# A change to a kernel

A Trainium2 kernel in raw Bass. Each change is traced through the code before it is run; then its result is given, and at the end why.

## The inputs

From the reference program:

~~~python
kernel_name = 'mk_seq_preln_d1_jaxref_r8_5925ab'
_drawn_inputs = setup_inputs
def setup_inputs(seed: int=0):
    np.random.seed(seed)
    _w = jnp.asarray
    def _L0_attn_setup():
        import jax, jax.numpy as jnp
        import numpy as np
        DIM = 128
        HEADS = 16
        DIM_HEAD = 64
        INNER = HEADS * DIM_HEAD
        key = jax.random.key(seed)
        kx, kqkv, kwo, kbo = jax.random.split(key, 4)
        x = jax.random.normal(kx, (4, 256, DIM), dtype=jnp.float32)
        w_qkv = jax.random.normal(kqkv, (DIM, 3 * INNER), dtype=jnp.float32) * (1.0 / np.sqrt(DIM))
        w_out = jax.random.normal(kwo, (INNER, DIM), dtype=jnp.float32) * (1.0 / np.sqrt(INNER))
        b_out = jax.random.normal(kbo, (DIM,), dtype=jnp.float32) * 0.01
        return {'x': x, 'w_qkv': w_qkv, 'w_out': w_out, 'b_out': b_out}
    _L0_attn_in = _L0_attn_setup()
    def _L0_ffn_setup():
        import jax, jax.numpy as jnp
        import numpy as np
        BLOCK = 16
        _GRID = jnp.array([0.0, 0.5, 1.0, 1.5, 2.0, 3.0, 4.0, 6.0], dtype=jnp.float32)
        _MID = jnp.array([0.25, 0.75, 1.25, 1.75, 2.5, 3.5, 5.0], dtype=jnp.float32)
        def fp4_quant_dequant(x):
            shape = x.shape
            xb = x.reshape(shape[:-1] + (shape[-1] // BLOCK, BLOCK))
            scale = jnp.max(jnp.abs(xb), axis=-1, keepdims=True) / 6.0
            scale = jnp.maximum(scale, jnp.float32(1e-12))
            xn = xb / scale
            idx = jnp.searchsorted(_MID, jnp.abs(xn))
            q = _GRID[idx] * jnp.sign(xn) * scale
            return q.reshape(shape)
        def fp4_linear(x, w):
            xq = fp4_quant_dequant(x)
            wq = fp4_quant_dequant(w)
            return jnp.einsum('bsk,nk->bsn', xq, wq)
        key = jax.random.key(seed)
        k1, k2, k3, k4 = jax.random.split(key, 4)
        H, I = (128, 352)
        x = jax.random.normal(k1, (4, 512, H), dtype=jnp.float32)
        w_gate = jax.random.normal(k2, (I, H), dtype=jnp.float32) * 0.02
        w_up = jax.random.normal(k3, (I, H), dtype=jnp.float32) * 0.02
        w_down = jax.random.normal(k4, (H, I), dtype=jnp.float32) * 0.02
        return {'x': x, 'w_gate': w_gate, 'w_up': w_up, 'w_down': w_down}
    _L0_ffn_in = _L0_ffn_setup()
    _d = {'L0_attn_x': _L0_attn_in['x'], 'L0_attn_w_qkv': _L0_attn_in['w_qkv'], 'L0_attn_w_out': _L0_attn_in['w_out'], 'L0_attn_b_out': _L0_attn_in['b_out'], 'L0_ffn_w_gate': _L0_ffn_in['w_gate'], 'L0_ffn_w_up': _L0_ffn_in['w_up'], 'L0_ffn_w_down': _L0_ffn_in['w_down']}
    _x0 = _d['L0_attn_x']
    _d['L0_attn_x'] = jax.random.normal(jax.random.fold_in(jax.random.key(seed), 1), (1, 2048, 128), dtype=_x0.dtype)
    del _x0
    return _d
def setup_inputs(seed=0):
    import zlib
    import numpy as np
    out = dict(_drawn_inputs(seed))
    spreads = {}
    factors = {'L0_attn_b_out': 5.528,
     'L0_ffn_w_gate': 5.535,
     'L0_ffn_w_up': 5.282,
     'L0_ffn_w_down': 5.296}
    for name, (base, spread) in spreads.items():
        noise = np.random.default_rng([zlib.crc32(name.encode()), seed]).standard_normal(out[name].shape)
        drawn = base * np.exp(spread * noise) if base else spread * noise
        out[name] = jnp.asarray(drawn.astype(out[name].dtype))
    for name, factor in factors.items():
        out[name] = (out[name] * factor).astype(out[name].dtype)
    return out
~~~

## The kernel

This version passes the check below. Parts that the changes do not touch are left out, as marked.

~~~python
from contextlib import ExitStack
import numpy as np
import concourse.bass as bass
from concourse import mybir
F32 = mybir.dt.float32
F32R = mybir.dt.float32r
BF16 = mybir.dt.bfloat16
I32 = mybir.dt.int32
ACT = mybir.ActivationFunctionType
ALU = mybir.AluOpType
AX = mybir.AxisListType
P = 128
N = 2048
DIM = 128
# ... lines 15 to 21 left out
QC = 512
CHUNKS = N // QC
TQ = QC // P
STEPS = N // P
BODY = 2 * CHUNKS
UNITS = PAIRS * CHUNKS
ITERS = UNITS // BODY
PAIRS_MX = CHUNKS * TQ
SLOTS = 2 * PAIRS_MX
PAIRS_AT = [1, 1, 1, 1, 2, 1, 1, 1, 1, 2, 1, 1, 1, 1, 0, 0]
P_BUFS = 4
Q_BUFS = 4
# ... lines 34 to 53 stand in the diff
PE_ORDER = ([("T", 0), ("T", 1), ("gu", 0), ("gu", 1), ("proj", 0), ("T", 2)] + [("gu", k) for k in range(2, 12)]
            + [("T", 3), ("gu", 12), ("gu", 13), ("ht", 0), ("gu", 14), ("ht", 1), ("down", 0), ("gu", 15)]
            + [step for k in range(2, 16) for step in (("ht", k), ("down", k - 1))] + [("down", 15)])
ACT_ORDER = ([("T", 0), ("T", 1), ("silu", 0), ("silu", 1), ("T", 2), ("sign", 4), ("abs", 4)]
             + [("silu", k) for k in range(2, 6)] + [("sign", 5), ("silu", 6), ("abs", 5), ("silu", 7)]
             + [("silu", 8), ("silu", 9), ("sign", 6), ("silu", 10), ("abs", 6), ("silu", 11)]
             + [("T", 3), ("silu", 12), ("silu", 13), ("ht", 0), ("sign", 7), ("silu", 14), ("ht", 1), ("silu", 15)]
             + [("abs", 7), ("ht", 2), ("sign", 8), ("ht", 3), ("abs", 8)] + [("ht", k) for k in range(4, 16)])
POOL_ORDER = [("times", 3), ("over", 4), ("over", 5), ("times", 4), ("over", 6), ("times", 5), ("over", 7),
              ("times", 6), ("over", 8), ("times", 7), ("times", 8)]
# ... lines 64 to 70 stand in the diff
        uses |= WEIGHTS_AT.get(w, {})
    return dict(sorted(uses.items()))
def misc_no(it, w, name, last):
    order = [(v, n) for v in range(BODY) for n in misc_at(v, last).values()]
    if last:
        order += [(BODY, "den"), (BODY, "proj")]
    return it * (BODY * len(MISC_AT)) + order.index((w, name))
def misc_before(it, w, last):
    return it * (BODY * len(MISC_AT)) + sum(len(misc_at(v, last)) for v in range(w))
def kq_no(it, w, name, last):
    order = [(v, n) for v in range(BODY) for n in ("K", "Q") if not skipped(n, v, last)]
    return it * (BODY * 2) + PRO_KQ + order.index((w, name)) + 1
def block_kernel(nc, x_in, w_qkv, w_out, b_out, w_gate, w_up, w_down, out):
    ctx = ExitStack()
    with ctx:
        def sb(name, shape, dt=F32, stack=ctx):
            return stack.enter_context(nc.sbuf_tensor(name, shape, dt))
        def sem(name):
            return ctx.enter_context(nc.semaphore(name))
        y = sb("y", [P, N // P, DIM])
        xhat_hi = sb("xhat_hi", [P, N], F32R)
        xhat_lo = sb("xhat_lo", [P, N], F32R)
        ident = sb("ident", [P, P])
        ident_r = sb("ident_r", [P, P], F32R)
        wx = sb("wx", [P, WX])
        wgu_t = sb("wgu_t", [P, 2 * FF])
        wd_t = sb("wd_t", [P, 3, DIM])
        stats = sb("stats", [P, N // P, 6])
        mv = sb("mv", [P, N // P, 2])
        root = sb("root", [P, 3, N // P])
        amax = sb("amax", [P, TQ * FF // BLOCK])
# ... lines 102 to 116 stand in the diff
        mrow = [sb(f"mrow{i}", [P, QC], F32R, attn) for i in range(2)]
        ones_r = sb("ones_r", [P, P], F32R, attn)
        probs = sb("probs", [P, P_BUFS, 2, QC], F32, attn)
        acc_pool = sb("acc_pool", [P, 2, 2, QC], F32, attn)
        acc_dve = sb("acc_dve", [P, 2, 2, QC], F32, attn)
        o_raw = sb("o_raw", [P, 2, QC], F32, attn)
        o_norm = sb("o_norm", [P, QC], F32, attn)
        rden = sb("rden", [P, QC], F32, attn)
        ones = sb("ones", [P, DH], F32, attn)
        wqkv = sb("wqkv", [P, 3, P], F32, attn)
        wqkv_hi = [sb(f"wqkv_hi{i}", [P, 3, P], F32R, attn) for i in range(2)]
        wqkv_lo = [sb(f"wqkv_lo{i}", [P, 3, P], F32R, attn) for i in range(2)]
        wo = [sb(f"wo{i}", [P, DIM], F32, attn) for i in range(2)]
        bias = sb("bias", [P, DIM], F32, attn)
# ... lines 131 to 136 stand in the diff
        sign.append(sb("sign1", [P, NH], BF16))
        grid.append(sb("grid1", [P, NH], BF16))
        xq_t = sb("xq_t", [P, N])
        hh = sb("hh", [P, 2, NH])
        hq = sb("hq", [P, 2, NH])
        hq_t = sb("hq_t", [P, 2, 3, P])
        silu = sb("silu", [P, 2, FF])
        s_ps = ctx.enter_context(nc.psum_tensor("s_ps", [P, 2, 2, QC], F32))
        mx_ps = ctx.enter_context(nc.psum_tensor("mx_ps", [P, 2, QC], F32))
        o_ps = ctx.enter_context(nc.psum_tensor("o_ps", [P, QC], F32))
        misc_ps = ctx.enter_context(nc.psum_tensor("misc_ps", [P, QC], F32))
        banks = [s_ps[:, 0, 0, :], s_ps[:, 0, 1, :], s_ps[:, 1, 0, :], s_ps[:, 1, 1, :],
                 mx_ps[:, 0, :], mx_ps[:, 1, :], o_ps[:, :], misc_ps[:, :]]
# ... lines 150 to 154 left out
        wqkv_split = sem("wqkv_split")
        wo_loaded = [sem(f"wo_loaded{i}") for i in range(2)]
        const_ready = sem("const_ready")
        zeros_ready = sem("zeros_ready")
        wx_zeroed = sem("wx_zeroed")
        ident_r_ready = sem("ident_r_ready")
        xhat_ready = sem("xhat_ready")
# ... lines 162 to 167 stand in the diff
        pro_v = sem("pro_v")
        dve_step = sem("dve_step")
        pool_step = sem("pool_step")
        s_ready = sem("s_ready")
        p_ready = sem("p_ready")
        pv_done = sem("pv_done")
        pool_adds = sem("pool_adds")
# ... lines 175 to 178 left out
        misc_ready = sem("misc_ready")
        misc_free = sem("misc_free")
        hi_done = sem("hi_done")
# ... lines 182 to 205 left out
        def at(it, per_unit, w, plus=0):
            return it * (BODY * per_unit) + (w * per_unit + plus)
        def after(it, per_unit, w, plus=0):
            return at(it, per_unit, w, plus) + START
        def par(w):
            return (w // CHUNKS) % 2
# ... lines 212 to 232 left out
        def buf(n):
            return n % 2 if n >= EARLY else 0
        def before(n):
            return max((m for m in range(n) if buf(m) == buf(n)), default=None)
# ... lines 237 to 240 left out
        def _(sp):
# ... lines 242 to 249 left out
            def body(it, last):
                for w in range(BODY):
                    pair = it * 2 + w // CHUNKS
                    if w % CHUNKS == 0 and not (last and w >= CHUNKS):
                        sp.wait_ge(misc_ready, misc_no(it, w, "proj", last) + 1)
                        sp.dma_start(wo[1 - par(w)][:, :], w_out[bass.ds((pair + 1) * P, P), :]) \
                            .then_inc(wo_loaded[1 - par(w)], 16)
                    if w % CHUNKS == 1 and not last:
# ... lines 258 to 270 left out
        def _(pool):
# ... lines 272 to 276 left out
            in_turn(pool.memset(wx[64:P, 2 * DIM:3 * DIM], 0.0), wx_zeroed)
            in_turn(pool.memset(wx[64:P, 5 * DIM:6 * DIM], 0.0), wx_zeroed)
            for k, w in enumerate((w_gate, w_up)):
                pool.dma_start(wx[:, 3 * k * DIM:(3 * k + 2) * DIM].rearrange("p (t d) -> p t d", t=2),
                               w[0:2 * P, :].rearrange("(t p) d -> p t d", p=P)).then_inc(ffw_loaded, 16)
                pool.dma_start(wx[0:FF - 2 * P, (3 * k + 2) * DIM:(3 * k + 3) * DIM], w[2 * P:FF, :]) \
                    .then_inc(ffw_loaded, 16)
            pool.dma_start(wx[:, 6 * DIM:WX], w_down).then_inc(ffw_loaded, 16)
            in_turn(pool.memset(ident[:, :], 0.0), pool_step)
# ... lines 286 to 291 stand in the diff
            in_turn(pool.memset(o_raw[:, 1, :], 0.0), zeros_ready)
            in_turn(pool.memset(wo[1][:, :], 0.0), zeros_ready)
            pool.wait_ge(bias_loaded, 16)
            pool.wait_ge(xhat_ready, N // P)
            pool.tensor_tensor(y[:, :, :], y[:, :, :], bias[:, :].unsqueeze(1).to_broadcast([P, N // P, DIM]),
                               ALU.add).then_inc(biased, 1)
            pool.sem_inc(pool_adds, START)
            def over_scale(n):
# ... lines 300 to 304 left out
                pool.tensor_tensor(by_block(scaled[buf(n)][:, 0:width]), by_block(src),
                                   each_block(binv[:, n % 3, 0:nb], nb), ALU.mult).then_inc(f_div, 1)
            def times_scale(n):
# ... lines 308 to 313 left out
                pool.tensor_tensor(by_block(dst), by_block(grid[buf(n)][:, 0:width]),
                                   each_block(bscale[:, n % 3, 0:nb], nb), ALU.mult).then_inc(f_quant, 1)
            def body(it, last):
                for w in range(BODY):
                    acc = acc_pool[:, w % 2, :, :]
                    for j in range(1, POOL_TILES):
# ... lines 320 to 324 left out
                        first = probs[:, 0, :, :] if j == 1 else acc
                        pool.tensor_tensor(acc, first, probs[:, j % P_BUFS, :, :], ALU.add) \
                            .then_inc(pool_adds, 1)
                        if last and w > CHUNKS and j == 9:
                            times_scale(w - CHUNKS - 1)
                    if last and w >= CHUNKS:
                        over_scale(w - CHUNKS)
            with pool.Fori(0, ITERS - 1) as it:
                body(it, False)
            body(ITERS - 1, True)
            for what, n in POOL_ORDER:
                over_scale(n) if what == "over" else times_scale(n)
        @block.scalar
# ... lines 338 to 343 stand in the diff
                act.wait_ge(maxrow_mm, count)
                for h in range(2):
                    row = slice(DH * h, DH * h + 1)
                    ins = act.activation(mrow[buf][row, :], mx_ps[row, h, :], ACT.Copy)
                ins.then_inc(maxrow_ready, 1)
            def split_weights(i, loaded):
                act.wait_ge(wqkv_loaded, loaded)
                act.activation(wqkv_hi[i][:, :, :], wqkv[:, :, :], ACT.Copy).then_inc(wqkv_high, 1)
            act.wait_ge(const_ready, 2)
            act.activation(ident_r[:, :], ident[:, :], ACT.Copy).then_inc(ident_r_ready, 1)
            split_weights(0, 16)
# ... lines 355 to 364 stand in the diff
                else:
                    act.activation(v_quarter(vv[0], c), ps, ACT.Copy).then_inc(pro_v, 1)
                if (name, c) == ("K", 3):
                    split_weights(1, 32)
            act.wait_ge(zeros_ready, ZEROED)
            act.sem_inc(p_ready, START)
            act.sem_inc(o_copied, START)
            max_row(0, 1)
            def signs(n):
# ... lines 374 to 377 left out
                act.activation(sign[buf(n)][:, 0:width], src, ACT.Sign).then_inc(f_sign, 1)
            def sizes(n):
                width = quantised(n)[2]
                act.wait_ge(f_div, n + 1)
                act.activation(scaled[buf(n)][:, 0:width], scaled[buf(n)][:, 0:width], ACT.Abs, scale=BELOW) \
                    .then_inc(f_abs, 1)
            def weights_t(name):
                if name == "down":
                    for i, (_, rows) in enumerate(FF_TILES):
                        ins = act.activation(wd_t[0:rows, i, :], misc_ps[0:rows, i * DIM:(i + 1) * DIM], ACT.Copy)
                else:
                    at0 = 0 if name == "gate" else FF
                    ins = act.activation(wgu_t[:, at0:at0 + FF], misc_ps[:, 0:FF], ACT.Copy)
                ins.then_inc(misc_free, 1)
            def body(it, last):
                for w in range(BODY):
                    for j in range(STEPS):
# ... lines 395 to 397 left out
                        act.activation(probs[:, j % P_BUFS, :, :], s_ps[:, j % 2, :, :], ACT.Exp, scale=SCALE) \
                            .then_inc(p_ready, 1)
                        if last and j - 1 in WEIGHTS_AT.get(w, {}):
                            name = WEIGHTS_AT[w][j - 1]
                            act.wait_ge(misc_ready, misc_no(it, w, name, last) + 1)
                            weights_t(name)
                        if last and w > CHUNKS and j == 2:
                            signs(w - CHUNKS - 1)
                            sizes(w - CHUNKS - 1)
                        if w % CHUNKS == 2 and j == 2 and not last:
                            act.wait_ge(misc_ready, misc_no(it, w - 1, "Q", last) + 1)
                            split_weights(par(w), it * 32 + (w // CHUNKS + 3) * 16)
# ... lines 410 to 415 stand in the diff
                                .then_inc(misc_free, 1)
                        if j == Q_AT + 1 and not skipped("Q", w, last):
                            act.wait_ge(misc_ready, misc_no(it, w, "Q", last) + 1)
                            q_high((w + 2) % Q_BUFS, misc_ps[:, :]).then_inc(hi_done, 1)
                    if not (last and w == BODY - 1):
                        max_row((w + 1) % 2, at(it, 1, w, 2))
                    act.wait_ge(pv_done, at(it, STEPS, w, STEPS + P_BUFS))
                    act.wait_ge(o_normed, after(it, 1, w))
                    act.activation(o_raw[:, w % 2, :], o_ps[:, :], ACT.Copy).then_inc(o_copied, 1)
# ... lines 425 to 429 left out
            for what, n in ACT_ORDER:
                if what == "sign":
                    signs(n)
                elif what == "abs":
                    sizes(n)
                elif what == "T":
                    act.wait_ge(f_xt, n + 1)
                    act.activation(xq_t[:, n * NX:(n + 1) * NX], banks[4], ACT.Copy).then_inc(f_xt_copied, 1)
                elif what == "silu":
# ... lines 439 to 441 left out
                    act.activation(silu[:, n % 2, :], banks[2 * (n % 2)][:, 0:FF], ACT.Silu).then_inc(f_silu, 1)
                else:
# ... lines 444 to 446 left out
                    for i, (_, rows) in enumerate(FF_TILES):
                        ins = act.activation(hq_t[0:rows, n % 2, i, :],
                                             banks[5 + n % 2][0:rows, i * P:(i + 1) * P], ACT.Copy)
                    ins.then_inc(f_ht_copied, 1)
        @block.vector
        def _(dve):
            step = [0]
            def inc(ins):
                step[0] += 1
                ins.then_inc(dve_step, 1)
            def settle():
                dve.wait_ge(dve_step, step[0])
# ... lines 459 to 480 left out
            def normalised(tiles, dst, ready=None):
                settle()
                for i, t in enumerate(tiles):
                    ins = dve.tensor_scalar(dst[:, i * DIM:(i + 1) * DIM], y[:, t, :], mv[:, t, 0:1],
                                            root[:, 1, t:t + 1], ALU.subtract, ALU.mult)
# ... lines 486 to 489 left out
            def grid_step(n, k):
                width = quantised(n)[2]
                a, c, g = scaled[buf(n)][:, 0:width], split[buf(n)][:, 0:width], grid[buf(n)][:, 0:width]
# ... lines 493 to 495 left out
                elif k == 1:
                    settle()
                    inc(dve.tensor_tensor(a, c, a, ALU.subtract))
                elif k == 2:
# ... lines 500 to 502 left out
                    inc(dve.tensor_tensor(g, c, a, ALU.subtract))
                else:
                    settle()
                    dve.wait_ge(f_sign, n + 1)
                    dve.tensor_tensor(g, g, sign[buf(n)][:, 0:width], ALU.mult).then_inc(f_grid, 1)
# ... lines 508 to 521 left out
            def quant_x(g):
# ... lines 523 to 526 left out
                block_scales(QUANTS.index(("x", g)))
            def k_low(i, c, ps):
                cols = slice(c * QC, (c + 1) * QC)
                return dve.tensor_tensor(k_lo[i][:, cols], ps, k_hi[i][:, cols].bitcast(F32), ALU.subtract)
            def q_low(i, ps):
                return dve.tensor_tensor(q_lo[i][:, :], ps, q_hi[i][:, :].bitcast(F32), ALU.subtract)
            def max_slot(n, count):
                dve.wait_ge(mx_ready, count)
                dve.tensor_reduce(part_max[:, n:n + 1], mx_ps[:, n % 2, :], AX.X, ALU.max).then_inc(mx_free, 1)
            def neg_maximum(count):
                dve.wait_ge(mx_free, count)
                dve.tensor_reduce(neg_max[:, :], part_max[:, :].rearrange("p (k n) -> p n k", k=CHUNKS),
                                  AX.X, ALU.max, negate=True).then_inc(negmax_ready, 1)
            def invert(it, w, last, t):
                cols = slice(t * P, (t + 1) * P)
                dve.wait_ge(misc_ready, misc_no(it, w, "den", last) + 1)
                ins = dve.reciprocal(rden[:, cols], misc_ps[:, cols])
                if t == TQ - 1:
                    ins.then_inc(misc_free, 1)
            def normalise(it, w, last):
                dve.wait_ge(misc_free, misc_no(it, w, "den", last) + START + 1)
                dve.wait_ge(o_copied, after(it, 1, w))
                dve.tensor_tensor(o_norm[:, :], o_raw[:, (w - 1) % 2, :], rden[:, :], ALU.mult).then_inc(o_normed, 1)
            def add_projection(it, w, last):
                c = (w - 1) % CHUNKS
                yc = y[:, c * TQ:(c + 1) * TQ, :]
                dve.wait_ge(misc_ready, misc_no(it, w, "proj", last) + 1)
                dve.tensor_tensor(yc, yc, misc_ps[:, :].rearrange("p (t d) -> p t d", t=TQ), ALU.add) \
                    .then_inc(misc_free, 1)
            def split_weights(i, count):
                dve.wait_ge(wqkv_high, count)
                dve.tensor_tensor(wqkv_lo[i][:, :, :], wqkv[:, :, :], wqkv_hi[i][:, :, :].bitcast(F32), ALU.subtract) \
# ... lines 559 to 561 left out
            moments(range(N // P))
            inverse_root(range(N // P))
            normalised(range(N // P), xhat, xhat_ready)
            split_weights(0, 1)
            for g in range(CHUNKS):
                cols = slice(g * QC, (g + 1) * QC)
                dve.wait_ge(xt_high, g + 1)
                dve.tensor_tensor(xhat_lo[:, cols], banks[g], xhat_hi[:, cols].bitcast(F32), ALU.subtract) \
                    .then_inc(xt_split, 1)
# ... lines 571 to 584 stand in the diff
            dve.memset(acc_dve[:, 1, 1, :], 1.0).then_inc(dve_adds, DVE_ADDS)
            dve.wait_ge(biased, 1)
            def body(it, last):
                for w in range(BODY):
                    ahead = not (last and w == BODY - 1)
                    sums = acc_dve[:, w % 2, :, :]
                    for j in range(STEPS):
                        pairs = range(sum(PAIRS_AT[:j]), sum(PAIRS_AT[:j + 1])) if ahead else []
                        for n in pairs[:1]:
                            max_slot(2 * n, at(it, PAIRS_MX, w + 1, n + 1))
                            max_slot(2 * n + 1, at(it, PAIRS_MX, w + 1, n + 1))
                        if j == 14 and ahead:
                            neg_maximum(at(it, SLOTS, w + 2))
                        if DEN_AT <= j < DEN_AT + TQ:
                            invert(it, w, last, j - DEN_AT)
                        if j == DEN_AT + TQ:
                            normalise(it, w, last)
                        if j == Q_AT + 2 and not skipped("Q", w, last):
                            dve.wait_ge(hi_done, kq_no(it, w, "Q", last))
                            q_low((w + 2) % Q_BUFS, misc_ps[:, :]).then_inc(misc_free, 1)
                        if j == K_AT + 2 and not skipped("K", w, last):
                            dve.wait_ge(hi_done, kq_no(it, w, "K", last))
                            k_low(1 - par(w), w % CHUNKS, misc_ps[:, :]).then_inc(misc_free, 1)
                        if j == PROJ_AT:
                            add_projection(it, w, last)
                        for n in pairs[1:]:
                            max_slot(2 * n, at(it, PAIRS_MX, w + 1, n + 1))
                            max_slot(2 * n + 1, at(it, PAIRS_MX, w + 1, n + 1))
                        if w % CHUNKS == 2 and j == 3 and not last:
                            split_weights(par(w), it * 2 + w // CHUNKS + 3)
                        if last and w == CHUNKS and j == PROJ_AT + 3:
                            dve.wait_ge(ffw_loaded, 80)
                            block_scales(0)
                        if last and w > CHUNKS:
                            tiles = range((w - CHUNKS - 1) * TQ, (w - CHUNKS) * TQ)
                            if 3 <= j <= 6:
                                grid_step(w - CHUNKS - 1, j - 3)
                            if j == PROJ_AT + 1:
                                dve.wait_ge(misc_free, misc_no(it, w, "proj", last) + START + 1)
                                moments(tiles)
                            if j == PROJ_AT + 2:
                                inverse_root(tiles)
                            if j == PROJ_AT + 3:
                                normalised(tiles, fx)
                            if j == PROJ_AT + 4:
                                block_scales(w - CHUNKS)
# ... lines 631 to 640 left out
                    dve.tensor_tensor(sums, sums, acc_pool[:, w % 2, :, :], ALU.add).then_inc(den_acc, 1)
# ... lines 642 to 644 left out
            for t in range(TQ):
                invert(ITERS - 1, BODY, True, t)
            normalise(ITERS - 1, BODY, True)
            def hidden(k):
                g = k // TQ
                if g >= 2 and k % TQ == 0:
                    dve.wait_ge(f_div, QUANTS.index(("h", g - 2)) + 1)
                    dve.wait_ge(f_sign, QUANTS.index(("h", g - 2)) + 1)
                dve.wait_ge(f_silu, k + 1)
                dve.tensor_tensor(hh[:, g % 2, (k % TQ) * FF:(k % TQ + 1) * FF], silu[:, k % 2, :],
                                  banks[2 * (k % 2) + 1][:, 0:FF], ALU.mult).then_inc(f_h, 1)
            def finish(g):
                yg = y[:, g * TQ:(g + 1) * TQ, :]
                dve.wait_ge(f_down, TQ * (g + 1))
                dve.tensor_tensor(yg, yg, banks[7].rearrange("p (t d) -> p t d", t=TQ), ALU.add).then_inc(f_out, 1)
            grid_value(EARLY - 1)
            add_projection(ITERS - 1, BODY, True)
            dve.wait_ge(misc_free, misc_no(ITERS - 1, BODY, "proj", True) + START + 1)
            quant_x(GROUPS - 1)
            for g in range(GROUPS):
                h = QUANTS.index(("h", g))
# ... lines 666 to 669 left out
                dve.wait_ge(f_h, TQ * (g + 1))
                block_scales(h)
            finish(0)
            grid_value(h - 1)
            finish(1)
            grid_value(h)
            finish(2)
# ... lines 677 to 687 stand in the diff
                    dst = ps[:, t * P:(t + 1) * P]
                    pe.matmul(dst, xhat_hi[:, rows], wqkv_hi[i][:, 2, :], start=True, stop=False)
                    pe.matmul(dst, xhat_hi[:, rows], wqkv_lo[i][:, 2, :], start=False, stop=False)
                    ins = pe.matmul(dst, xhat_lo[:, rows], wqkv_hi[i][:, 2, :], start=False, stop=True)
# ... lines 692 to 706 stand in the diff
            def max_scores(n, i, q):
                kq, t = slot_of(n)
# ... lines 709 to 715 stand in the diff
                    t, h = i // 2, i % 2
                    ins = pe.matmul(mx_ps[:, h, t * P:(t + 1) * P], neg_max[:, i:i + 1].to_broadcast([P, P]),
                                    ident_r[:, :], start=True, stop=True)
                return ins
            pe.wait_ge(const_ready, 2)
            for g in range(CHUNKS):
                pe.wait_ge(xhat_ready, TQ * (g + 1))
                for t in range(TQ):
                    row = (g * TQ + t) * DIM
                    ins = pe.transpose(banks[g][:, t * P:(t + 1) * P], xhat[:, row:row + DIM], ident[:, :])
                ins.then_inc(xt_ready, 1)
# ... lines 727 to 745 stand in the diff
            pe.wait_ge(zeros_ready, ZEROED)
            pe.wait_ge(pro_v, CHUNKS)
            pe.wait_ge(pro_lo, len(PRO_LO))
            scores(0, 0, 0, 0, 0, 1).then_inc(s_ready, 1)
            pe.sem_inc(pv_done, P_BUFS)
            def misc(name, it, w, last):
# ... lines 752 to 765 stand in the diff
                                           ident[:, :])
                elif name in ("gate", "up"):
                    pe.wait_ge(f_quant, 1)
                    for i, (row, rows) in enumerate(FF_TILES):
                        col = (i if name == "gate" else 3 + i) * DIM
                        ins = pe.transpose(ps[:, row:row + rows], wx[0:rows, col:col + DIM], ident[0:rows, 0:rows])
                elif name == "den":
                    pe.wait_ge(den_acc, after(it, 1, w, 1))
                    for h in range(2):
                        ins = pe.matmul(ps[DH * h:DH * (h + 1), :], ones[:, :], acc_dve[:, (w - 1) % 2, h, :],
                                        start=True, stop=True)
                else:
                    if c == 1:
                        pe.wait_ge(wo_loaded[par(w)], it * 16 + 16)
                    pe.wait_ge(o_normed, after(it, 1, w, 1))
                    for t in range(TQ):
                        ins = pe.matmul(ps[:, t * P:(t + 1) * P], o_norm[:, t * P:(t + 1) * P], wo[par(w - 1)][:, :],
                                        start=True, stop=True)
                ins.then_inc(misc_ready, 1)
            def weighted(it, w, j):
# ... lines 786 to 788 left out
                for h in range(2):
                    ins = pe.matmul(o_ps[DH * h:DH * (h + 1), :], vv[par(w)][:, j, DH * h:DH * (h + 1)],
                                    probs[:, j % P_BUFS, h, :], start=(j == 0), stop=(j == STEPS - 1))
                ins.then_inc(pv_done, 1)
            def body(it, last):
                for w in range(BODY):
                    ahead = not (last and w == BODY - 1)
                    pe.wait_ge(misc_free, misc_before(it, w, last) + START)
                    for j in range(STEPS):
                        pairs = range(sum(PAIRS_AT[:j]), sum(PAIRS_AT[:j + 1])) if ahead else []
                        def row_maxima(pairs):
# ... lines 800 to 807 stand in the diff
                            scores((j + 1) % 2, par(w), w % Q_BUFS, w, j + 1,
                                   between=lambda: row_maxima(pairs[:1])).then_inc(s_ready, 1)
                        if j in misc_at(w, last):
                            misc(misc_at(w, last)[j], it, w, last)
                        if j % 2:
                            weighted(it, w, j - 1)
                            weighted(it, w, j)
# ... lines 815 to 818 left out
                        if j == STEPS - 1 and ahead:
                            pe.wait_ge(p_ready, after(it, STEPS, w, j))
                            scores(0, par(w + 1), (w + 1) % Q_BUFS, w + 1, 0, at(it, 1, w, 2)).then_inc(s_ready, 1)
# ... lines 822 to 824 left out
            misc("den", ITERS - 1, BODY, True)
            def transpose_h(k, g):
                if k >= 2:
                    pe.wait_ge(f_ht_copied, k - 1)
                for i, (col, rows) in enumerate(FF_TILES):
                    start = (k % TQ) * FF + col
                    ins = pe.transpose(banks[5 + k % 2][0:rows, i * P:(i + 1) * P], hq[:, g % 2, start:start + rows],
                                       ident[:, :])
                ins.then_inc(f_ht, 1)
            def down(k):
                pe.wait_ge(f_ht_copied, k + 1)
                for i, (_, rows) in enumerate(FF_TILES):
                    ins = pe.matmul(banks[7][:, (k % TQ) * DIM:(k % TQ + 1) * DIM], hq_t[0:rows, k % 2, i, :],
                                    wd_t[0:rows, i, :], start=(i == 0), stop=(i == len(FF_TILES) - 1))
                ins.then_inc(f_down, 1)
            for what, n in PE_ORDER:
                if what == "T":
                    pe.wait_ge(f_quant, QUANTS.index(("x", n)) + 1)
                    if n:
                        pe.wait_ge(f_xt_copied, n)
                    for t in range(TQ):
                        row = (n * TQ + t) * DIM
                        ins = pe.transpose(banks[4][:, t * P:(t + 1) * P], xq[:, row:row + DIM], ident[:, :])
                    ins.then_inc(f_xt, 1)
                elif what == "gu":
# ... lines 850 to 852 left out
                    for i in range(2):
                        ins = pe.matmul(banks[2 * (n % 2) + i][:, 0:FF], xq_t[:, n * P:(n + 1) * P],
                                        wgu_t[:, i * FF:(i + 1) * FF], start=True, stop=True)
                    ins.then_inc(f_gu, 1)
                elif what == "proj":
                    misc("proj", ITERS - 1, BODY, True)
                elif what == "ht":
                    pe.wait_ge(f_quant, QUANTS.index(("h", n // TQ)) + 1)
                    transpose_h(n, n // TQ)
                else:
                    if n == 0:
                        pe.wait_ge(misc_free, misc_no(ITERS - 1, BODY, "proj", True) + START + 1)
                    elif n % TQ == 0:
                        pe.wait_ge(f_out, n // TQ)
                    down(n)
_INS = ["L0_attn_x", "L0_attn_w_qkv", "L0_attn_w_out", "L0_attn_b_out", "L0_ffn_w_gate", "L0_ffn_w_up",
        "L0_ffn_w_down"]
def kernel(**inputs):
# ... lines 871 to 874 left out
    for name in _INS:
        a = np.ascontiguousarray(inputs[name])
        arrays[f"in_{name}"] = a
        args.append(nc.dram_tensor(f"in_{name}", a.shape, mybir.dt.from_np(a.dtype), kind="ExternalInput").ap())
    out = nc.dram_tensor("out", (1, N, DIM), F32, kind="ExternalOutput").ap()
    block_kernel(nc, *args, out)
    return run_bass_kernel_spmd(nc, [arrays], core_ids=[0]).results[0]["out"]
~~~

## The check

Each version is built for the chip and then run in the instruction-level simulator with its race detector on. The run must end, and the outputs must be finite and agree with the reference within bounds. A version can fail by a data race, a semaphore race, a deadlock, NaN or inf, wrong values, a read of memory that it has not written, or a refusal by the build. The simulator fills memory that was never written with NaN and refuses most reads of bytes that still belong to an earlier tile. The race detector takes semaphore waits and drains, with what follows from them, as order. Queue order serves between TensorE's matmuls and transposes, except in the row-tile case below; on another engine it does not order a compute instruction's write after an earlier compute instruction's read, whatever the distance. It also counts as data races, when nothing orders them, two engines on one PSUM bank and 32-partition quadrant, reads included; two matmuls from different row tiles of one tiling mode into one bank and quadrant; and two Pool instructions in which different Q7 cores both read or both write the same 16 partitions, the cores being counted from each operand's start partition. A wait on an engine's compute instruction covers its earlier compute instructions. Most reads of SBUF or PSUM bytes last written under another tensor's name are refused, padding included.

## Change 1, to the kernel above

~~~diff
--- before.py
+++ after.py
@@ -34,20 +34,26 @@
 POOL_TILES = 13
 POOL_ADDS = POOL_TILES - 1
 DVE_ADDS = STEPS - POOL_TILES - 1
-DEN_AT, K_AT, PROJ_AT, V_AT, Q_AT = 1, 5, 9, 8, 10
-MISC_AT = {DEN_AT: "den", K_AT: "K", PROJ_AT: "proj", V_AT: "V", Q_AT: "Q"}
+DEN_AT, RAW_AT, V_AT, PROJ_AT, Q_AT, K_AT = 1, 5, 8, 9, 10, 13
+MISC_AT = {DEN_AT: "den", RAW_AT: "raw", V_AT: "V", PROJ_AT: "proj", Q_AT: "Q", K_AT: "K"}
+BACK = 2
 START = 1
 ZEROED = 5
-WEIGHTS_AT = {6: {K_AT: "gate", V_AT: "up"}, 7: {K_AT: "down"}}
+WEIGHTS_AT = {6: {RAW_AT: "gate", V_AT: "up"}, 7: {RAW_AT: "down"}}
 PRO_KQ = CHUNKS + 2
 FF_TILES = [(0, 128), (128, 128), (256, 96)]
 GROUPS = N // (TQ * P)
-PRO_MM = [("Q", 0), ("K", 0), ("K", 1), ("max", 0), ("K", 2), ("max", 1), ("K", 3), ("Q", 1), ("V", 0),
-          ("max", 2), ("V", 1), ("V", 2), ("max", 3), ("V", 3)]
-PRO_BANK = {("Q", 0): 7, ("Q", 1): 6} | {(name, c): c for name in "KV" for c in range(CHUNKS)}
-PRO_MADE = [step for step in PRO_MM if step[0] != "max"]
-PRO_HI = [("Q", 0), ("K", 0), ("K", 1), ("K", 2), ("K", 3), ("Q", 1)]
-PRO_LO = [("K", 0), ("K", 1), ("K", 2), ("K", 3), ("Q", 0), ("Q", 1)]
+PRO_MM = ([("Q", 0)] + [("raw", c) for c in range(CHUNKS)]
+          + [("T", 0), ("T", 1), ("max", 0), ("T", 2), ("max", 1), ("T", 3), ("K", 0), ("K", 1), ("max", 2),
+             ("K", 2), ("K", 3), ("Q", 1), ("max", 3)] + [("V", c) for c in range(CHUNKS)])
+PRO_BANK = ({("Q", 0): 7, ("Q", 1): 6} | {(name, c): c for name in ("raw", "K", "V") for c in range(CHUNKS)}
+            | {("T", g): 6 + g % 2 for g in range(CHUNKS)})
+PRO_MADE = [step for step in PRO_MM if step[0] not in ("max", "T")]
+PRO_OUT = [step for step in PRO_MM if step[0] != "max"]
+PRO_HI = [step for step in PRO_OUT if step[0] in ("Q", "K")]
+PRO_DVE = [("lo", ("Q", 0)), ("max", 0), ("T", 0), ("T", 1), ("max", 1), ("T", 2), ("T", 3), ("lo", ("K", 0)), ("max", 2),
+           ("lo", ("K", 1)), ("max", 3), ("neg", 0), ("lo", ("K", 2)), ("lo", ("K", 3)), ("lo", ("Q", 1))]
+PRO_LO = [n for what, n in PRO_DVE if what == "lo"]
 WX = 6 * DIM + FF
 QUANTS = [("w", 0), ("x", 0), ("x", 1), ("x", 2), ("x", 3), ("h", 0), ("h", 1), ("h", 2), ("h", 3)]
 EARLY = 4
@@ -64,7 +70,7 @@
 SPLIT = 2.0 ** 22 + 1
 BELOW = 1 - 2.0 ** -24
 def skipped(name, w, last):
-    return last and ((name in ("K", "V") and w >= CHUNKS) or (name == "Q" and w >= BODY - 2))
+    return last and ((name in ("raw", "K", "V") and w >= CHUNKS) or (name == "Q" and w >= BODY - 2))
 def misc_at(w, last):
     uses = {j: name for j, name in MISC_AT.items() if not skipped(name, w, last)}
     if last:
@@ -102,15 +108,20 @@
         bscale = sb("bscale", [P, 3, TQ * FF // BLOCK])
         binv = sb("binv", [P, 3, TQ * FF // BLOCK])
         NX, NH = TQ * DIM, TQ * FF
+        steps = ExitStack()
+        dx_hi = sb("dx_hi", [P, N], F32R, steps)
+        dx_lo = sb("dx_lo", [P, N], F32R, steps)
+        steps.close()
         xq = sb("xq", [P, N])
         fx = sb("fx", [P, NX])
         scaled, split = [sb("scaled0", [P, NH])], [sb("split0", [P, NH])]
         sign, grid = [sb("sign0", [P, NH], BF16)], [sb("grid0", [P, NH], BF16)]
         attn = ExitStack()
-        k_hi, k_lo, vv = [], [], []
+        k_hi, k_lo, k_raw, vv = [], [], [], []
         for i in range(2):
             k_hi.append(sb(f"k_hi{i}", [P, N], F32R, attn))
             k_lo.append(sb(f"k_lo{i}", [P, N], F32R, attn))
+            k_raw.append(sb(f"k_raw{i}", [P, N], F32R, attn))
             vv.append(sb(f"vv{i}", [P, STEPS, P], F32, attn))
         q_hi = [sb(f"q_hi{i}", [P, QC], F32R, attn) for i in range(Q_BUFS)]
         q_lo = [sb(f"q_lo{i}", [P, QC], F32R, attn) for i in range(Q_BUFS)]
@@ -131,6 +142,7 @@
         part_max = sb("part_max", [P, SLOTS], F32, attn)
         neg_max = sb("neg_max", [P, 2 * TQ], F32R, attn)
         xhat = acc_dve[:, :, :, :].rearrange("p b h q -> p (b h q)")
+        dxhat = acc_pool[:, :, :, :].rearrange("p b h q -> p (b h q)")
         attn.close()
         scaled.append(sb("scaled1", [P, NH]))
         split.append(sb("split1", [P, NH]))
@@ -162,6 +174,11 @@
         xt_ready = sem("xt_ready")
         xt_high = sem("xt_high")
         xt_split = sem("xt_split")
+        dx_ready = sem("dx_ready")
+        dt_ready = sem("dt_ready")
+        dt_high = sem("dt_high")
+        dt_split = sem("dt_split")
+        raw_done = sem("raw_done")
         biased = sem("biased")
         pro_mm = sem("pro_mm")
         pro_lo = sem("pro_lo")
@@ -286,6 +303,11 @@
             in_turn(pool.affine_select(out=ident[:, :], in_=ident[:, :], compare_op=ALU.not_equal, fill=1.0,
                                        base=0, pattern=[[-1, P]], channel_multiplier=1), const_ready)
             in_turn(pool.memset(ones[:, :], 1.0), const_ready)
+            for g in range(CHUNKS):
+                first = BACK if g == 0 else g * TQ
+                cols, back = slice(first * DIM, (g + 1) * TQ * DIM), slice((first - BACK) * DIM, ((g + 1) * TQ - BACK) * DIM)
+                pool.wait_ge(xhat_ready, TQ * (g + 1))
+                pool.tensor_tensor(dxhat[:, cols], xhat[:, cols], xhat[:, back], ALU.subtract).then_inc(dx_ready, 1)
             in_turn(pool.memset(ones_r[:, :].bitcast(F32), 1.0), zeros_ready)
             for i in range(2):
                 in_turn(pool.memset(mrow[i][:, :].bitcast(F32), 0.0), zeros_ready)
@@ -338,6 +360,8 @@
         def _(act):
             def k_high(i, c, ps):
                 return act.activation(k_hi[i][:, c * QC:(c + 1) * QC], ps, ACT.Copy)
+            def k_raws(i, c, ps):
+                return act.activation(k_raw[i][:, c * QC:(c + 1) * QC], ps, ACT.Copy)
             def q_high(i, ps):
                 return act.activation(q_hi[i][:, :], ps, ACT.Copy)
             def max_row(buf, count):
@@ -355,10 +379,16 @@
             for g in range(CHUNKS):
                 act.wait_ge(xt_ready, g + 1)
                 act.activation(xhat_hi[:, g * QC:(g + 1) * QC], banks[g], ACT.Copy).then_inc(xt_high, 1)
-            for name, c in PRO_MADE:
+            for name, c in PRO_OUT:
+                ps = banks[PRO_BANK[name, c]]
+                if name == "T":
+                    act.wait_ge(dt_ready, c + 1)
+                    act.activation(dx_hi[:, c * QC:(c + 1) * QC], ps, ACT.Copy).then_inc(dt_high, 1)
+                    continue
                 act.wait_ge(pro_mm, PRO_MADE.index((name, c)) + 1)
-                ps = banks[PRO_BANK[name, c]]
-                if name == "K":
+                if name == "raw":
+                    k_raws(0, c, ps).then_inc(raw_done, 1)
+                elif name == "K":
                     k_high(0, c, ps).then_inc(hi_done, 1)
                 elif name == "Q":
                     q_high(c, ps).then_inc(hi_done, 1)
@@ -410,6 +440,9 @@
                         if j == K_AT + 1 and not skipped("K", w, last):
                             act.wait_ge(misc_ready, misc_no(it, w, "K", last) + 1)
                             k_high(1 - par(w), w % CHUNKS, misc_ps[:, :]).then_inc(hi_done, 1)
+                        if j == RAW_AT + 1 and not skipped("raw", w, last):
+                            act.wait_ge(misc_ready, misc_no(it, w, "raw", last) + 1)
+                            k_raws(1 - par(w), w % CHUNKS, misc_ps[:, :]).then_inc(misc_free, 1)
                         if j == V_AT + 1 and not skipped("V", w, last):
                             act.wait_ge(misc_ready, misc_no(it, w, "V", last) + 1)
                             act.activation(v_quarter(vv[1 - par(w)], w % CHUNKS), misc_ps[:, :], ACT.Copy) \
@@ -571,14 +604,21 @@
             dve.sem_inc(den_acc, START)
             dve.sem_inc(o_normed, START)
             dve.sem_inc(misc_free, START)
-            for name, c in PRO_LO:
-                dve.wait_ge(hi_done, PRO_HI.index((name, c)) + 1)
-                low = k_low(0, c, banks[PRO_BANK[name, c]]) if name == "K" else q_low(c, banks[PRO_BANK[name, c]])
-                low.then_inc(pro_lo, 1)
-                if name == "K":
-                    for n in range(c * 2 * TQ, (c + 1) * 2 * TQ):
-                        max_slot(n, n // 2 + 1)
-                if (name, c) == ("Q", 0):
+            for what, n in PRO_DVE:
+                if what == "T":
+                    cols = slice(n * QC, (n + 1) * QC)
+                    dve.wait_ge(dt_high, n + 1)
+                    dve.tensor_tensor(dx_lo[:, cols], banks[PRO_BANK["T", n]], dx_hi[:, cols].bitcast(F32), ALU.subtract) \
+                        .then_inc(dt_split, 1)
+                elif what == "lo":
+                    name, c = n
+                    dve.wait_ge(hi_done, PRO_HI.index(n) + 1)
+                    low = k_low(0, c, banks[PRO_BANK[n]]) if name == "K" else q_low(c, banks[PRO_BANK[n]])
+                    low.then_inc(pro_lo, 1)
+                elif what == "max":
+                    for m in range(n * 2 * TQ, (n + 1) * 2 * TQ):
+                        max_slot(m, m // 2 + 1)
+                else:
                     neg_maximum(SLOTS)
             split_weights(1, 2)
             dve.memset(acc_dve[:, 1, 0, :], 1.0).then_inc(den_acc, 1)
@@ -677,11 +717,13 @@
             finish(3)
         @block.tensor
         def _(pe):
-            def project(ps, i, part, c):
+            def project(ps, i, part, c, hi, lo):
                 cols = slice(c * QC, (c + 1) * QC)
-                pe.matmul(ps, wqkv_hi[i][:, part, :], xhat_hi[:, cols], start=True, stop=False)
-                pe.matmul(ps, wqkv_lo[i][:, part, :], xhat_hi[:, cols], start=False, stop=False)
-                return pe.matmul(ps, wqkv_hi[i][:, part, :], xhat_lo[:, cols], start=False, stop=True)
+                pe.matmul(ps, wqkv_hi[i][:, part, :], hi[:, cols], start=True, stop=False)
+                pe.matmul(ps, wqkv_lo[i][:, part, :], hi[:, cols], start=False, stop=False)
+                return pe.matmul(ps, wqkv_hi[i][:, part, :], lo[:, cols], start=False, stop=True)
+            def project_raw(ps, i, c):
+                return pe.matmul(ps, wqkv_hi[i][:, 1, :], xhat_hi[:, c * QC:(c + 1) * QC], start=True, stop=True)
             def project_v(ps, i, c):
                 for t in range(TQ):
                     rows = slice((c * TQ + t) * P, (c * TQ + t + 1) * P)
@@ -692,15 +734,16 @@
                 return ins
             def scores(buf, i, q, unit, j, maximum=None, between=lambda: None):
                 keys = slice(j * P, (j + 1) * P)
-                parts = [(k_hi[i][:, keys], q_hi[q]), (k_hi[i][:, keys], q_lo[q]), (k_lo[i][:, keys], q_hi[q]),
-                         (ones_r[:, :], mrow[unit % 2])]
+                parts = [(k_hi[i][:, keys], q_hi[q]), (k_hi[i][:, keys], q_lo[q]), (k_lo[i][:, keys], q_hi[q])]
+                if j < BACK:
+                    parts.append((ones_r[:, :], mrow[unit % 2]))
                 for n, (stationary, moving) in enumerate(parts):
                     if n == len(parts) - 1 and maximum is not None:
                         pe.wait_ge(maxrow_ready, maximum)
                     for h in range(2):
                         rows = slice(DH * h, DH * (h + 1))
-                        ins = pe.matmul(s_ps[:, buf, h, :], stationary[rows, :], moving[rows, :], start=(n == 0),
-                                        stop=(n == len(parts) - 1))
+                        ins = pe.matmul(s_ps[:, buf, h, :], stationary[rows, :], moving[rows, :],
+                                        start=(n == 0 and j < BACK), stop=(n == len(parts) - 1), skip_group_check=True)
                     if n == 1:
                         between()
                 return ins
@@ -709,7 +752,7 @@
                 for h in range(2):
                     rows = slice(DH * h, DH * (h + 1))
                     ins = pe.matmul(mx_ps[:, h, :], q_hi[q][rows, t * P:(t + 1) * P],
-                                    k_hi[i][rows, kq * QC:(kq + 1) * QC], start=True, stop=True)
+                                    k_raw[i][rows, kq * QC:(kq + 1) * QC], start=True, stop=True)
                 return ins
             def max_rows():
                 for i in range(2 * TQ):
@@ -727,19 +770,39 @@
             pe.wait_ge(wqkv_split, 1)
             for name, c in PRO_MM:
                 if name == "max":
-                    pe.wait_ge(hi_done, PRO_HI.index(("K", c)) + 1)
+                    pe.wait_ge(raw_done, c + 1)
                     for n in range(c * TQ, (c + 1) * TQ):
                         if n:
                             pe.wait_ge(mx_free, 2 * n)
                         max_scores(n, 0, 0).then_inc(mx_ready, 1)
                     continue
-                pe.wait_ge(xt_split, c + 1)
                 ps = banks[PRO_BANK[name, c]]
-                if name == "V":
-                    pe.wait_ge(pro_lo, c + 1)
+                if name == "T":
+                    pe.wait_ge(dx_ready, c + 1)
+                    if c == 1:
+                        pe.wait_ge(pro_lo, PRO_LO.index(("Q", 0)) + 1)
+                    if c >= 2:
+                        pe.wait_ge(dt_split, c - 1)
+                    for t in range(TQ):
+                        tile = c * TQ + t
+                        source = xhat if tile < BACK else dxhat
+                        ins = pe.transpose(ps[:, t * P:(t + 1) * P], source[:, tile * DIM:(tile + 1) * DIM], ident[:, :])
+                    ins.then_inc(dt_ready, 1)
+                elif name == "K":
+                    pe.wait_ge(dt_split, c + 1)
+                    pe.wait_ge(raw_done, c + 1)
+                    project(ps, 0, 1, c, dx_hi, dx_lo).then_inc(pro_mm, 1)
+                elif name == "raw":
+                    pe.wait_ge(xt_split, c + 1)
+                    project_raw(ps, 0, c).then_inc(pro_mm, 1)
+                elif name == "V":
+                    pe.wait_ge(pro_lo, PRO_LO.index(("K", c)) + 1)
                     project_v(ps, 0, c).then_inc(pro_mm, 1)
                 else:
-                    project(ps, 0, 0 if name == "Q" else 1, c).then_inc(pro_mm, 1)
+                    if c == 1:
+                        pe.wait_ge(dt_split, CHUNKS)
+                    pe.wait_ge(xt_split, c + 1)
+                    project(ps, 0, 0, c, xhat_hi, xhat_lo).then_inc(pro_mm, 1)
             pe.wait_ge(ident_r_ready, 1)
             pe.wait_ge(negmax_ready, 1)
             max_rows().then_inc(maxrow_mm, 1)
@@ -752,14 +815,16 @@
                 c = w % CHUNKS
                 pe.wait_ge(misc_free, misc_no(it, w, name, last) + START)
                 ps = misc_ps[:, :]
-                if name == "K":
+                if name == "raw":
                     if c == 0:
                         pe.wait_ge(wqkv_split, it * 2 + w // CHUNKS + 2)
-                    ins = project(ps, 1 - par(w), 1, c)
+                    ins = project_raw(ps, 1 - par(w), c)
+                elif name == "K":
+                    ins = project(ps, 1 - par(w), 1, c, dx_hi, dx_lo)
                 elif name == "V":
                     ins = project_v(ps, 1 - par(w), c)
                 elif name == "Q":
-                    ins = project(ps, par(w + 2), 0, (w + 2) % CHUNKS)
+                    ins = project(ps, par(w + 2), 0, (w + 2) % CHUNKS, xhat_hi, xhat_lo)
                 elif name == "down":
                     for i, (row, rows) in enumerate(FF_TILES):
                         ins = pe.transpose(ps[0:rows, i * DIM:(i + 1) * DIM], wx[:, 6 * DIM + row:6 * DIM + row + rows],
@@ -800,8 +865,8 @@
                             for n in pairs:
                                 pe.wait_ge(mx_free, at(it, SLOTS, w + 1, 2 * n))
                                 if w % CHUNKS == CHUNKS - 1 and n == PAIRS_MX - TQ:
-                                    if not skipped("K", w, last):
-                                        pe.wait_ge(misc_free, misc_no(it, w, "K", last) + START + 1)
+                                    if not skipped("raw", w, last):
+                                        pe.wait_ge(misc_free, misc_no(it, w, "raw", last) + START + 1)
                                 max_scores(n, par(w + 1), (w + 1) % Q_BUFS).then_inc(mx_ready, 1)
                         if j < STEPS - 1:
                             pe.wait_ge(p_ready, after(it, STEPS, w, j))
~~~

### Trace

1. Hunks in order.
 - Constants: `RAW_AT` is 5, `K_AT` moves from 5 to 13 and `Q_AT` stays 10. `MISC_AT` gets six entries. `BACK = 2`, and the prologue lists are new.
 - `skipped` gains "raw".
 - SBUF: `dx_hi`/`dx_lo` in a stack that closes at once, `k_raw` twice, and `dxhat` as a view of `acc_pool`.
 - Semaphores `dx_ready`, `dt_ready`, `dt_high`, `dt_split`, `raw_done`.
 - Pool: four subtractions into `dxhat`.
 - ACT: `k_raws`, a prologue over `PRO_OUT`, and a raw branch at j = 6.
 - DVE: a prologue over `PRO_DVE`.
 - PE: `project` takes hi/lo, plus `project_raw`. `scores` accumulates over s_ps from j = 2 on, `max_scores` reads `k_raw`, T steps use banks 6/7, and `misc` and the row-maximum wait change.

2. Does SBUF still fit? Fixed tensors from `y` to `binv`: 3·8192 + 1024 + 4480 + 2816 + 1536 + 384 + 128 + 192 + 352 + 2112 = 37600. `xq` to `grid0` adds 27136, giving 64736, and the 16384 bytes of dx lie inside that range. The attention part is 65536 (k_hi, k_lo, k_raw, vv) + 16384 + 4096 + 512 + 16384 + 16384 + 4096 + 2048 + 2048 + 256 + 1536 + 6144 + 1024 + 512 + 160 = 137120. The total is 201856 bytes. The Trainium skill's SBUF page gives about 208 KiB usable (212992), so it fits.

3. Can a tensor aliasing dx be written too early? The last read of dx is the K projection at w = 3 of the last iteration. The first printed aliased writer is `over_scale(0)` into `scaled0` at w = 4, for `("w", 0)`, whose scales come from `block_scales(0)` on DVE at w = 4, j = 12. DVE has by then waited `misc_ready` for w = 4's proj, later on PE than w = 3's K. The wait joining Pool to DVE is in left-out lines. Nothing printed shows a conflict.

4. `dxhat`: g = 0 writes columns 256:512 from 0:256, and g = 1 writes 512:1024 from 256:768 after `xhat_ready` 8. Tiles 0 and 1 are never written, but PE takes `source = xhat if tile < BACK`. Later `dve.memset(acc_dve[:, 1, ...])` overwrites xhat. DVE has by then waited `dt_high` 4, which follows `dt_ready` 4, which follows `dx_ready` 4, so Pool's reads and PE's transposes are over.

5. Prologue banks. Raw c takes bank c after `xt_split` c+1. T0 takes bank 6. T1 takes bank 7 after `pro_lo` 1, when Q0's low part has been read. T2 and T3 wait `dt_split` 1 and 2. K c waits `raw_done` c+1. Q1 takes bank 6 after `dt_split` 4. V c waits `pro_lo` c+2, when K c's low part is read. Each reuse is closed by its wait.

6. Prologue progress. DVE order: lo Q0, max0, T0, T1, max1, T2, T3, lo K0, max2, lo K1, max3, neg, lo K2, lo K3, lo Q1. PE: T0, T1, max0, T2 (`dt_split` 1, which DVE gives after max0), max1, T3, K0, K1, max2, K2, K3, Q1, max3, V. Before max2, DVE needs `hi_done` 2 from K0, already issued by PE; before max3 it needs 3 from K1, also issued. PE's V0 needs `pro_lo` 2, already given. The prologue runs through. `PRO_HI` has six entries, so `hi_done` ends at 6 = `PRO_KQ`.

7. Accumulated scores. For j = 0, 1, n = 0 has `start` true; for j ≥ 2 it is false, so bank pair j%2 adds the difference to the sum from j−2. The skill's PSUM page allows a synchronised read of a partial sum in mid-group, and VectorE/ScalarE accesses do not alter the written-bits. PE waits `p_ready` at 16w+j+1, so exp j−1 has finished reading the bank that scores j+1 rewrites. The row maximum enters at j < 2 and carries forward. This holds.

8. Does `misc` numbering agree in the loop? At it = 0, w = 0: den 0, raw 1, V 2, proj 3, Q 4, K 5. Each has one `misc_free` increment: den DVE, raw ACT, V ACT, proj DVE, Q DVE (`q_low`), K DVE (`k_low`). `misc_no` is built from sorted `misc_at`, so it follows the new order.

9. Does `hi_done` numbering agree as well? `kq_no` is not in the diff: `order = [(v, n) for v in range(BODY) for n in ("K", "Q") ...]`, returning `it * (BODY * 2) + PRO_KQ + order.index((w, name)) + 1`. For w = 0, K is 7 and Q is 8. That order was right with K at 5 and Q at 10. Now Q is at 10 and K at 13.
 ACT at w = 0 reaches `j == Q_AT + 1` = 11, runs `q_high` and raises `hi_done` from 6 to 7. Its `k_high` stands at `j == K_AT + 1` = 14.
 DVE at `j == Q_AT + 2` = 12 does `dve.wait_ge(hi_done, kq_no(it, w, "Q", last))`, that is ≥ 8. The value is 7.

10. Can anything else supply the eighth increment? `k_raws` raises `raw_done` in the prologue and `misc_free` in the loop, never `hi_done`. Only `k_high` at j = 14 remains, after `misc_ready` ≥ misc_no(K)+1 = 6. PE issues K at j = 13 after `pe.wait_ge(misc_free, 5 + 1)`. By then `misc_free` is START 1 + den + raw + V + proj = 5. The sixth is `q_low(...).then_inc(misc_free, 1)`, which DVE issues only after `hi_done` 8.
 The cycle is DVE (hi_done 8) → ACT `k_high` → PE K → misc_free 6 → DVE `q_low`. No schedule breaks it.

11. Remaining places. At w = 3 the row maximum for n = 12 falls at j = 10 and waits for raw's `misc_free`, with raw issued at j = 5: fine. `k_raw[0]` is rewritten from w = 4, its last reader being the maxima during w = 2. `wqkv_hi[0]` is rewritten at w = 2 after w = 1's Q; K there uses index 1. No other fault shows.

12. The prologue and the aliasing hold on the printed lines. The first fault met is the stale K-before-Q order in `kq_no`, in the first unit of the first iteration and certain on every schedule. The forecast is a deadlock.

Verdict before the run: it deadlocks (chance of passing: 2 in 100).

### Result

The version deadlocked.

~~~text
DeadlockException: Deadlock detected!
simulate(): machine quiescent with 22 timeline(s) still parked — deadlock:
  Core 0: PE waits for ACT, ACT waits for PE.
  The program has branches, so an instruction said to be still to come may never run.
  Core 0: PE is stuck at I-6100 (Matmult, kernel.py:722): misc_free (Sem139) is 5 and must be >= 6. ACT I-1304 (Activation, kernel.py:364) adds 1 on each pass of its loop, and ACT is stuck in that loop at I-1380; 86 more instructions would add to it.
  Core 0: ACT is 
~~~

## Trying a fix

Steps 9 and 10 found this fault. The PE line shows K's `project` waiting for `misc_free` 6 with 5 held. The sixth is `q_low`'s, behind the `hi_done` count that `kq_no` sets too high. The ACT line is cut. `kq_no` must list Q before K, matching `Q_AT` 10 and `K_AT` 13.

~~~diff
--- before.py
+++ after.py
@@ -85,5 +85,5 @@
     return it * (BODY * len(MISC_AT)) + sum(len(misc_at(v, last)) for v in range(w))
 def kq_no(it, w, name, last):
-    order = [(v, n) for v in range(BODY) for n in ("K", "Q") if not skipped(n, v, last)]
+    order = [(v, n) for v in range(BODY) for n in ("Q", "K") if not skipped(n, v, last)]
     return it * (BODY * 2) + PRO_KQ + order.index((w, name)) + 1
 def block_kernel(nc, x_in, w_qkv, w_out, b_out, w_gate, w_up, w_down, out):
~~~

In unit 0 `q_low` now waits for `hi_done` 7, given by `q_high` at j = 11, and `k_low` for 8, given by `k_high` at j = 14. Both finish inside the 16 steps, and the next unit begins with a wait on `misc_free` that covers them. No count or space changes. The remaining risk is a fault hidden behind the first unit: aliasing of dx through left-out lines, or rounding in the accumulated scores. Chance of passing: 84 in 100.

The patched version passed the check.

The run confirms that ranking Q before K in `kq_no` ends the deadlock, and the check found no second fault behind it; the patched version was not run on a chip. The patch cures the fault and gives up no part of the change. It adds no order beyond what the code needs: in unit 0 `k_low` now waits for 8, which `k_high` gives, where the stale value 7 would have been met by `q_high` alone. The forecast's "No count or space changes" holds for increments and space, but `kq_no`'s wait values for K and Q do change. No other printed place needs mending.

## Why change 1 failed

The rule comes from the code: a wait value made by `kq_no` must count the `hi_done` increments in the order in which ACT issues them. Before the change, `K_AT` at 5 stood ahead of `Q_AT` at 10, so ranking K first was right. A chip would hang too: the Trainium skill's hang page lists unsatisfiable semaphore waits as a cause (not run).

The trace in hindsight. The forecast of a deadlock was right, and steps 9 and 10 decided it. The SBUF total of 201856 bytes, the `misc_no` values 0 to 5 and `PRO_KQ` = 6 hold on a recount. Step 3 left the link from Pool to DVE to left-out lines. The failing run stopped inside the loop, which bears out step 6, that the prologue runs through. The patched version, which differs from the failing one only in `kq_no`, settles for the check the aliasing of `dx_hi`/`dx_lo`, the carried scores in step 7 and the buffer reuse in step 11.

To carry over. When a change moves the slots at which two producers raise one shared semaphore, recount every helper that turns that order into a wait value, including helpers outside the diff such as `kq_no`.
